# Reordering of the prologue: weight and x loads, the first conditioning and aggregated-bias matmuls, weight splits, and moving the LoRA low-part split to another engine

A Trainium2 kernel in raw Bass, reviewed for correctness before it was run.

## The reference

~~~python
import numpy as np
import jax
import jax.numpy as jnp
def _softmax(x, axis=-1):
    return jax.nn.softmax(x, axis=axis)
def _gelu(x):
    return jax.nn.gelu(x, approximate=True)
def _silu(x):
    return jax.nn.silu(x)
def _sigmoid(x):
    return jax.nn.sigmoid(x)
def _layernorm(x, axis=-1, eps=1e-05):
    m = jnp.mean(x, axis=axis, keepdims=True)
    v = jnp.var(x, axis=axis, keepdims=True)
    return (x - m) / jnp.sqrt(v + eps)
def _scatter_add(tgt, idx, src, axis=0):
    return tgt.at[idx].add(src)
def _segment_sum(src, seg, n):
    return jax.ops.segment_sum(src, seg, n)
kernel_name = 'mk_adaln_ffn_d1_seqx_r4_e15d12'
def setup_inputs(seed: int=0):
    np.random.seed(seed)
    _w = jnp.asarray
    def _rec_inputs():
        import jax
        import jax.numpy as jnp
        _rk = jax.random.key(seed)
        x = -0.000125 + 0.9999 * jax.random.normal(jax.random.fold_in(_rk, 1), (64, 64, 1024), jnp.float32)
        _lenS = 64 - jax.random.randint(jax.random.fold_in(_rk, 7), (64,), 0, max(1, 64 // 4) + 1, jnp.int32)
        _lenS2 = 64 - jax.random.randint(jax.random.fold_in(_rk, 8), (64,), 0, max(1, 64 // 4) + 1, jnp.int32)
        cond_128 = 0.0061147 + 1.02565 * jax.random.normal(jax.random.fold_in(_rk, 11), (64, 128), jnp.float32)
        return (x, cond_128)
    x, cond_128 = _rec_inputs()
    def _L0_cond_setup():
        import jax, jax.numpy as jnp
        import numpy as np
        K = 8
        T = 1.0
        D_EMBD = 128
        IN_C = 64
        OUT_C = 64
        BS = 32
        H = 1024
        HID = 128
        key = jax.random.key(seed)
        ks = jax.random.split(key, 10)
        s = lambda fan_in: 1.0 / np.sqrt(fan_in)
        return {'x': jax.random.normal(ks[0], (BS, IN_C, H), dtype=jnp.float32), 'embedding': jax.random.normal(ks[1], (BS, D_EMBD), dtype=jnp.float32), 'W0': jax.random.normal(ks[2], (D_EMBD, HID), dtype=jnp.float32) * s(D_EMBD), 'b0': jnp.zeros((HID,), dtype=jnp.float32), 'W1': jax.random.normal(ks[3], (HID, HID), dtype=jnp.float32) * s(HID), 'b1': jnp.zeros((HID,), dtype=jnp.float32), 'W2': jax.random.normal(ks[4], (HID, K), dtype=jnp.float32) * s(HID), 'b2': jnp.zeros((K,), dtype=jnp.float32), 'weight': jax.random.normal(ks[5], (K, OUT_C, IN_C, 1), dtype=jnp.float32) * s(IN_C), 'bias_k': jax.random.normal(ks[6], (K, OUT_C), dtype=jnp.float32) * 0.1}
    _L0_cond_all = _L0_cond_setup()
    _L0_cond_in = {k: v for k, v in _L0_cond_all.items() if k in ('W0', 'b0', 'W1', 'b1', 'W2', 'b2', 'weight', 'bias_k')}
    del _L0_cond_all
    def _L0_ffn_setup():
        import jax, jax.numpy as jnp
        import numpy as np
        RANKS = (8, 16, 32, 64)
        TOPK = 1
        SCALING = 1.0 / 4
        key = jax.random.key(seed)
        ks = jax.random.split(key, 7)
        D_IN, D_OUT, MAX_R, N_RANKS = (1024, 1024, 64, len(RANKS))
        B_, S_ = (4, 512)
        return {'hidden_states': jax.random.normal(ks[0], (B_, S_, D_IN), jnp.float32), 'W': jax.random.normal(ks[1], (D_OUT, D_IN), jnp.float32) * 0.02, 'b': jax.random.normal(ks[2], (D_OUT,), jnp.float32) * 0.02, 'A': jax.random.normal(ks[3], (MAX_R, D_IN), jnp.float32) * 0.02, 'B': jnp.zeros((D_OUT, MAX_R), jnp.float32) + jax.random.normal(ks[4], (D_OUT, MAX_R), jnp.float32) * 0.02, 'gate_w': jax.random.normal(ks[5], (N_RANKS, D_IN), jnp.float32) * 0.02, 'gate_b': jax.random.normal(ks[6], (N_RANKS,), jnp.float32) * 0.02}
    _L0_ffn_all = _L0_ffn_setup()
    _L0_ffn_in = {k: v for k, v in _L0_ffn_all.items() if k in ('W', 'b', 'A', 'B', 'gate_w', 'gate_b')}
    del _L0_ffn_all
    return {'x': x, 'cond_128': cond_128, 'L0_cond_W0': _L0_cond_in['W0'], 'L0_cond_b0': _L0_cond_in['b0'], 'L0_cond_W1': _L0_cond_in['W1'], 'L0_cond_b1': _L0_cond_in['b1'], 'L0_cond_W2': _L0_cond_in['W2'], 'L0_cond_b2': _L0_cond_in['b2'], 'L0_cond_weight': _L0_cond_in['weight'], 'L0_cond_bias_k': _L0_cond_in['bias_k'], 'L0_ffn_W': _L0_ffn_in['W'], 'L0_ffn_b': _L0_ffn_in['b'], 'L0_ffn_A': _L0_ffn_in['A'], 'L0_ffn_B': _L0_ffn_in['B'], 'L0_ffn_gate_w': _L0_ffn_in['gate_w'], 'L0_ffn_gate_b': _L0_ffn_in['gate_b']}
def reference(x, cond_128, L0_cond_W0, L0_cond_b0, L0_cond_W1, L0_cond_b1, L0_cond_W2, L0_cond_b2, L0_cond_weight, L0_cond_bias_k, L0_ffn_W, L0_ffn_b, L0_ffn_A, L0_ffn_B, L0_ffn_gate_w, L0_ffn_gate_b):
    import jax
    import jax.numpy as jnp
    def _L0_cond_ref(x, embedding, W0, b0, W1, b1, W2, b2, weight, bias_k):
        import jax, jax.numpy as jnp
        import numpy as np
        K = 8
        T = 1.0
        D_EMBD = 128
        IN_C = 64
        OUT_C = 64
        BS = 32
        H = 1024
        HID = 128
        h = jax.nn.gelu(embedding @ W0 + b0, approximate=False)
        h = jax.nn.gelu(h @ W1 + b1, approximate=False)
        att = jax.nn.softmax((h @ W2 + b2) / T, axis=-1)
        agg_w = jnp.einsum('bk,koi->boi', att, weight[..., 0])
        agg_b = att @ bias_k
        out = jnp.einsum('boi,bih->boh', agg_w, x) + agg_b[:, :, None]
        return out
    def _L0_ffn_ref(hidden_states, W, b, A, B, gate_w, gate_b):
        import jax, jax.numpy as jnp
        import numpy as np
        RANKS = (8, 16, 32, 64)
        TOPK = 1
        SCALING = 1.0 / 4
        bsz, seq, d_in = hidden_states.shape
        out = jnp.einsum('bsd,od->bso', hidden_states, W) + b
        x = hidden_states.reshape(-1, d_in)
        scores = x @ gate_w.T + gate_b
        probs = jax.nn.softmax(scores, axis=-1)
        routing_weights, selected = jax.lax.top_k(probs, TOPK)
        routing_weights = routing_weights / jnp.sum(routing_weights, axis=-1, keepdims=True)
        lora_outputs = jnp.stack([x @ A[:r, :].T @ B[:, :r].T for r in RANKS], axis=1)
        sel = jnp.take_along_axis(lora_outputs, selected[:, :, None], axis=1)
        final = jnp.sum(sel * routing_weights[:, :, None], axis=1)
        return out + final.reshape(bsz, seq, -1)
    x = x + _L0_ffn_ref(_L0_cond_ref(x, cond_128, L0_cond_W0, L0_cond_b0, L0_cond_W1, L0_cond_b1, L0_cond_W2, L0_cond_b2, L0_cond_weight, L0_cond_bias_k), L0_ffn_W, L0_ffn_b, L0_ffn_A, L0_ffn_B, L0_ffn_gate_w, L0_ffn_gate_b)
    return x
_drawn_inputs = setup_inputs
def setup_inputs(seed=0):
    import zlib
    import numpy as np
    out = dict(_drawn_inputs(seed))
    spreads = {'L0_cond_b0': (0.0, 0.8), 'L0_cond_b1': (0.0, 0.483), 'L0_cond_b2': (0.0, 0.445)}
    factors = {'L0_ffn_b': 2.883, 'L0_ffn_gate_w': 3.42, 'L0_ffn_gate_b': 8.0}
    for name, (base, spread) in spreads.items():
        noise = np.random.default_rng([zlib.crc32(name.encode()), seed]).standard_normal(out[name].shape)
        drawn = base * np.exp(spread * noise) if base else spread * noise
        out[name] = jnp.asarray(drawn.astype(out[name].dtype))
    for name, factor in factors.items():
        out[name] = (out[name] * factor).astype(out[name].dtype)
    return out
~~~

## The kernel before

This version passed the check below.

~~~python
from contextlib import ExitStack
import concourse.bass as bass
from concourse import mybir
F32 = mybir.dt.float32
F32R = mybir.dt.float32r
ALU = mybir.AluOpType
ACT = mybir.ActivationFunctionType
AX_X = mybir.AxisListType.X
P = 128
BANK = 512
RANKS = (8, 16, 32, 64)
def adaln_ffn(nc, x, layer0, layer12, b2, kernels, bias_k, wag, b, bt, gate_b, out):
    NB, C, H = x.shape
    O = b.shape[0]
    R = bt.shape[0]
    E = gate_b.shape[0]
    K = bias_k.shape[0]
    HID = layer0.shape[0]
    T = NB * C // P
    KC = H // P
    PAIRS = KC // 2
    RE = R + E
    NCOL = O + RE
    BANKS = 3
    CB = NCOL // BANKS
    UNROLL = 4
    ROW_BH, ROW_BL = 64, 96
    LAST_BANKS = (2, 0, 1)
    K_TRANSPOSE, K_LORA = 2, 4
    W_POOL = (0, 1, 3, 5, 7)
    assert P == 2 * C and HID == P and NB == C and KC == 8
    assert layer0.shape[1] == NB + HID + 1 and layer12.shape[1] == HID + K + 1 and wag.shape[1] == NCOL
    assert NCOL % (2 * BANKS) == 0 and CB <= BANK and O > (BANKS - 1) * CB
    assert len(RANKS) == E and RANKS[-1] == R == C and T % UNROLL == 0 and T * K <= BANK
    x_t = x.rearrange("(t b) c h -> t (b c) h", b=2)
    out_t = out.rearrange("(t b) c h -> t (b c) h", b=2)
    with ExitStack() as ctx:
        def sb(name, shape, dt=F32):
            return ctx.enter_context(nc.sbuf_tensor(name, shape, dt))
        def sem(name):
            return ctx.enter_context(nc.semaphore(name))
        xin = sb("xin", [P, UNROLL, H])
        wraw = sb("wraw", [P, KC, NCOL])
        ysum = wraw[:, 0:2, 0:H]
        xh = sb("xh", [P, 2, H], F32R)
        xl = sb("xl", [P, 2, H], F32R)
        bias_lo = sb("bias_lo", [P, 2, 2, P])
        hb = sb("hb", [P, 2, 2 * P])
        hh = sb("hh", [P, 2, KC, P], F32R)
        hl = sb("hl", [P, 2, KC, P], F32R)
        wth = sb("wth", [P, KC, NCOL], F32R)
        wtl = sb("wtl", [P, KC, NCOL], F32R)
        bt_h = sb("bt_h", [P, O], F32R)
        bt_l = sb("bt_l", [P, O], F32R)
        aggb = sb("aggb", [P, T, P])
        ident = sb("ident", [P, P])
        kern = sb("kern", [P, C, K])
        attp = sb("attp", [P, T, K])
        prod = sb("prod", [P, C, K])
        aggw = sb("aggw", [P, C])
        bd = sb("bd", [P, 2, 2 * P], F32R)
        gbias = sb("gbias", [P, RE])
        u = sb("u", [P, RE])
        pmax = sb("pmax", [P, E])
        um = sb("um", [P, R])
        usplit = sb("usplit", [P, 2 * R])
        ut_hl = sb("ut_hl", [P, P], F32R)
        ut_h1 = sb("ut_h1", [P, P], F32R)
        cw0 = sb("cw0", [P, NB + HID + 1])
        condt, w0, b0_col = cw0[:, 0:NB], cw0[:, NB:NB + HID], cw0[:, NB + HID:]
        cw12 = sb("cw12", [P, HID + K + 1])
        w1, w2, b1_col = cw12[:, 0:HID], cw12[:, HID:HID + K], cw12[:, HID + K:]
        b2r = sb("b2r", [NB, K])
        bk = sb("bk", [K, C])
        h1t = sb("h1t", [P, NB])
        h2t = sb("h2t", [P, NB])
        logit = sb("logit", [NB, K])
        expo = sb("expo", [NB, K])
        att = sb("att", [NB, K])
        sm = sb("sm", [NB, 4])
        warm = sb("warm", [1, 2])
        attt = sb("attt", [K, NB])
        aggbn = sb("aggbn", [NB, C])
        own = sb("own", [NB, 2, T])
        attd = sb("attd", [NB, 2 * T, K])
        ones = sb("ones", [NB, P])
        attbk = sb("attbk", [K, 4, C])
        own0 = sb("own0", [NB, 2, C])
        bt_raw = sb("bt_raw", [P, O])
        brow = sb("brow", [P, O])
        agg_scratch = nc.dram_tensor("agg_scratch", [NB, C], F32, kind="Internal").ap()
        p_out = ctx.enter_context(nc.psum_tensor("p_out", [P, 2, BANKS, BANK], F32))
        p_mix = ctx.enter_context(nc.psum_tensor("p_mix", [P, 2, BANK], F32))
        ps_h1 = p_out[:, 1, 0, 0:NB]
        ps_h2 = p_out[:, 1, 1, 0:NB]
        ps_logit = p_out[0:NB, 1, 0, P:P + K]
        ps_attp0 = p_out[:, 1, 1, P:P + K]
        ps_attt = p_out[0:K, 1, 2, 0:NB]
        ps_aggb0 = p_out[:, 1, 0, 2 * P:2 * P + 4 * C]
        ps_attp = p_out[:, 1, 1, 2 * P:2 * P + T * K]
        ps_aggbn = p_out[0:NB, 1, 2, P:P + C]
        s_ident = sem("s_ident")
        s_clear = sem("s_clear")
        s_cond0_in = sem("s_cond0_in")
        s_cond1_in = sem("s_cond1_in")
        s_cond2_in = sem("s_cond2_in")
        s_kern_in = sem("s_kern_in")
        s_bk_in = sem("s_bk_in")
        s_w_in = [sem(f"s_w_in{i}") for i in range(KC)]
        s_lora_in = sem("s_lora_in")
        s_gate_in = sem("s_gate_in")
        s_x_in = [sem(f"s_x_in{i}") for i in range(UNROLL)]
        s_stored = [sem(f"s_stored{i}") for i in range(2)]
        s_aggb_out = sem("s_aggb_out")
        s_aggb_in = sem("s_aggb_in")
        s_aggb0 = sem("s_aggb0")
        s_xl0 = sem("s_xl0")
        s_cond_mm = sem("s_cond_mm")
        s_gelu = sem("s_gelu")
        s_sm = sem("s_sm")
        s_exp = sem("s_exp")
        s_att = sem("s_att")
        s_attt = sem("s_attt")
        s_attd = sem("s_attd")
        s_attbk = sem("s_attbk")
        s_aggbn = sem("s_aggbn")
        s_attp = sem("s_attp")
        s_wt_hi = sem("s_wt_hi")
        s_wt_lo = sem("s_wt_lo")
        s_wt_pool = sem("s_wt_pool")
        s_bt_hi = sem("s_bt_hi")
        s_bt_lo = sem("s_bt_lo")
        s_prod = sem("s_prod")
        s_aggw = sem("s_aggw")
        s_xh = sem("s_xh")
        s_bdh = sem("s_bdh")
        s_xl = sem("s_xl")
        s_mix = sem("s_mix")
        s_bias = sem("s_bias")
        s_hb = sem("s_hb")
        s_hh = sem("s_hh")
        s_hl = sem("s_hl")
        s_main = sem("s_main")
        s_chain = sem("s_chain")
        s_um = sem("s_um")
        s_ut = sem("s_ut")
        s_utc = sem("s_utc")
        s_lora = sem("s_lora")
        s_y = sem("s_y")
        CHAIN = 4
        block = ctx.enter_context(nc.Block())
        def follows(i, j, n):
            return not isinstance(i, int) or i * UNROLL + j >= n
        def run(engine, step, first):
            for t in range(1, first):
                step(0, t)
            loops = (T - 2 - first) // UNROLL
            with engine.Fori(0, loops) as i:
                for j in range(first, first + UNROLL):
                    step(i, j)
            for t in range(first + loops * UNROLL, T - 1):
                step(t // UNROLL, t % UNROLL)
        def splits(i, j):
            return not isinstance(i, int) or i * UNROLL + j + 2 < T
        def bank_columns(n):
            return slice(n * CB, min((n + 1) * CB, O))
        @block.sync
        def _(sp):
            sp.dma_start(cw0[:, :], layer0).then_inc(s_cond0_in, 16)
            sp.dma_start(xin[:, 0, :], x_t[0]).then_inc(s_x_in[0], 16)
            sp.dma_start(b2r[:, :], b2.partition_broadcast(NB)).then_inc(s_cond2_in, 16)
            for h in (slice(0, C), slice(C, P)):
                sp.dma_start(kern[h, :, :], kernels).then_inc(s_kern_in, 16)
            sp.dma_start(bk[:, :], bias_k).then_inc(s_bk_in, 16)
            for k in range(KC):
                sp.dma_start(wraw[:, k, :], wag[k * P:(k + 1) * P, :]).then_inc(s_w_in[k], 16)
                if k == 2:
                    sp.dma_start(xin[:, 1, :], x_t[1]).then_inc(s_x_in[1], 16)
            sp.wait_ge(s_aggbn, 1)
            sp.dma_start(agg_scratch, aggbn[:, :]).then_inc(s_aggb_out, 16)
            sp.dma_start(xin[:, 2, :], x_t[2]).then_inc(s_x_in[2], 16)
            for h in (slice(0, R), slice(R, P)):
                sp.dma_start(bt_raw[h, :], bt).then_inc(s_lora_in, 16)
            sp.wait_ge(s_clear, 4)
            for r in (ROW_BH, ROW_BL):
                sp.dma_start(brow[r:r + 1, :], b.rearrange("(a o) -> a o", a=1)).then_inc(s_lora_in, 16)
            sp.dma_start(gbias[:, R:RE], gate_b.partition_broadcast(P)).then_inc(s_gate_in, 16)
            sp.wait_ge(s_aggb_out, 16)
            sp.dma_start(aggb[:, 2:, :].rearrange("p t n -> p (t n)"),
                         agg_scratch[4:, :].rearrange("b c -> (b c)").partition_broadcast(P)).then_inc(s_aggb_in, 16)
            sp.dma_start(xin[:, 3, :], x_t[3]).then_inc(s_x_in[3], 16)
            def store(i, j):
                sp.wait_ge(s_y, i * UNROLL + (j + 1))
                sp.dma_start(out_t[i * UNROLL + j], ysum[:, j % 2, :]).then_inc(s_stored[j % 2], 16)
            with sp.Fori(0, T // UNROLL - 1) as i:
                for j in range(UNROLL):
                    store(i, j)
                    sp.dma_start(xin[:, j, :], x_t[i * UNROLL + (j + UNROLL)]).then_inc(s_x_in[j], 16)
            for j in range(UNROLL - 1):
                store(T // UNROLL - 1, j)
            for m, n in enumerate(LAST_BANKS):
                cols = bank_columns(n)
                sp.wait_ge(s_y, T + m)
                sp.dma_start(out_t[T - 1][:, cols], ysum[:, (T - 1) % 2, cols]).then_inc(s_stored[(T - 1) % 2], 16)
            sp.wait_ge(s_stored[0], 16 * T // 2)
            sp.wait_ge(s_stored[1], 16 * (T // 2 + BANKS - 1))
        @block.gpsimd
        def _(pool):
            nc.gpsimd.memset(ident[:, :], 0.0).then_inc(s_ident, 1)
            nc.gpsimd.memset(own[:, :, :], 0.0).then_inc(s_ident, 1)
            nc.gpsimd.memset(own0[:, :, :], 0.0).then_inc(s_ident, 1)
            pool.wait_ge(s_ident, 3)
            nc.gpsimd.affine_select(out=ident[:, :], in_=ident[:, :], compare_op=ALU.not_equal, fill=1.0, base=0,
                                    pattern=[[-1, P]], channel_multiplier=1).then_inc(s_ident, 1)
            nc.gpsimd.affine_select(out=own[:, :, :], in_=own[:, :, :], compare_op=ALU.not_equal, fill=1.0, base=0,
                                    pattern=[[-1, 2], [-2, T]], channel_multiplier=1).then_inc(s_ident, 1)
            nc.gpsimd.affine_select(out=own0[:, :, :], in_=own0[:, :, :], compare_op=ALU.not_equal, fill=1.0, base=0,
                                    pattern=[[-1, 2], [0, C]], channel_multiplier=1).then_inc(s_ident, 1)
            nc.gpsimd.memset(gbias[:, :], 0.0).then_inc(s_clear, 1)
            nc.gpsimd.memset(brow[:, :], 0.0).then_inc(s_clear, 1)
            nc.gpsimd.memset(bd[:, :, :].bitcast(F32), 0.0).then_inc(s_clear, 1)
            nc.gpsimd.memset(ut_h1[:, :].bitcast(F32), 1.0).then_inc(s_clear, 1)
            def x_lo(t):
                pool.wait_ge(s_xh, t + 1)
                nc.gpsimd.tensor_tensor(xl[:, t % 2, :], xin[:, t, :], xh[:, t % 2, :].bitcast(F32),
                                        ALU.subtract).then_inc(s_xl0, 1)
            def w_lo(k):
                pool.wait_ge(s_wt_hi, k + 1)
                nc.gpsimd.tensor_tensor(wtl[:, k, :], wraw[:, k, :], wth[:, k, :].bitcast(F32),
                                        ALU.subtract).then_inc(s_wt_pool, 1)
            x_lo(0)
            pool.wait_ge(s_ident, 6)
            pool.wait_ge(s_att, 1)
            nc.gpsimd.tensor_tensor(attd[:, :, :],
                                    own[:, :, :].rearrange("p d t -> p (d t)").unsqueeze(2).broadcast_to([NB, 2 * T, K]),
                                    att[:, :].unsqueeze(1).broadcast_to([NB, 2 * T, K]), ALU.mult).then_inc(s_attd, 1)
            w_lo(W_POOL[0])
            w_lo(W_POOL[1])
            x_lo(1)
            for k in W_POOL[2:]:
                w_lo(k)
            x_lo(2)
        @block.scalar
        def _(act):
            act.wait_ge(s_sm, 1)
            nc.scalar.activation(warm[:, 1:2], warm[:, 0:1], ACT.Gelu)
            act.dma_start(cw12[:, :], layer12).then_inc(s_cond1_in, 16)
            def w_hi(k):
                act.wait_ge(s_w_in[k], 16)
                nc.scalar.activation(wth[:, k, :], wraw[:, k, :], ACT.Copy).then_inc(s_wt_hi, 1)
            def x_hi(i, j):
                act.wait_ge(s_x_in[j % UNROLL], i * 16 + 16 * (j // UNROLL + 1))
                if follows(i, j, 2):
                    act.wait_ge(s_mix, i * PAIRS * UNROLL + PAIRS * (j - 1))
                nc.scalar.activation(xh[:, j % 2, :], xin[:, j % UNROLL, :], ACT.Copy).then_inc(s_xh, 1)
            def bd_hi(i, j):
                act.wait_ge(s_aggw, i * UNROLL + (j + 1))
                nc.scalar.activation(bd[0:C, j % 2, 0:C], aggw[0:C, :], ACT.Copy)
                nc.scalar.activation(bd[C:P, j % 2, C:P], aggw[C:P, :], ACT.Copy).then_inc(s_bdh, 1)
            def hidden_hi(i, j, g):
                act.wait_ge(s_hb, i * PAIRS * UNROLL + (PAIRS * j + g + 1))
                if g == 0 and follows(i, j, 2):
                    act.wait_ge(s_main, i * UNROLL + (j - 1))
                dst = hh[:, j % 2, 2 * g:2 * g + 2, :].rearrange("p k n -> p (k n)")
                nc.scalar.activation(dst, hb[:, g % 2, :], ACT.Copy).then_inc(s_hh, 1)
            def u_transposed(i, j):
                act.wait_ge(s_ut, i * UNROLL + (j + 1))
                if follows(i, j, 1):
                    act.wait_ge(s_lora, i * UNROLL + j)
                src = p_mix[:, 0, 0:P]
                nc.scalar.activation(ut_hl[:, :], src, ACT.Copy)
                nc.scalar.activation(ut_h1[0:R, :], src[0:R, :], ACT.Copy).then_inc(s_utc, 1)
            act.wait_ge(s_cond0_in, 16)
            act.wait_ge(s_cond_mm, 1)
            nc.scalar.activation(h1t[:, :], ps_h1, ACT.Gelu, bias=b0_col).then_inc(s_gelu, 1)
            act.wait_ge(s_cond1_in, 16)
            act.wait_ge(s_cond_mm, 2)
            nc.scalar.activation(h2t[:, :], ps_h2, ACT.Gelu, bias=b1_col).then_inc(s_gelu, 1)
            nc.scalar.activation(warm[:, 1:2], warm[:, 0:1], ACT.Exp)
            act.wait_ge(s_sm, 4)
            nc.scalar.activation(expo[:, :], logit[:, :], ACT.Exp, bias=sm[:, 1:2],
                                 accum_out=sm[:, 2:3]).then_inc(s_exp, 1)
            w_hi(0)
            w_hi(1)
            act.wait_ge(s_clear, 4)
            bd_hi(0, 0)
            w_hi(2)
            hidden_hi(0, 0, 0)
            hidden_hi(0, 0, 1)
            act.wait_ge(s_xh, 1)
            x_hi(0, 1)
            hidden_hi(0, 0, 2)
            hidden_hi(0, 0, 3)
            w_hi(3)
            w_hi(4)
            bd_hi(0, 1)
            for k in range(5, KC):
                w_hi(k)
            x_hi(0, 2)
            for g in range(PAIRS):
                hidden_hi(0, 1, g)
                if g == 1:
                    bd_hi(0, 2)
            act.wait_ge(s_lora_in, 16 * 4)
            nc.scalar.activation(bt_h[:, :], bt_raw[:, :], ACT.Copy).then_inc(s_bt_hi, 1)
            nc.scalar.activation(bt_l[R:P, :], brow[R:P, :], ACT.Copy).then_inc(s_bt_hi, 1)
            def step(i, j):
                hidden_hi(i, j + 1, 0)
                u_transposed(i, j - 1)
                if splits(i, j):
                    x_hi(i, j + 2)
                    bd_hi(i, j + 2)
                for g in range(1, PAIRS):
                    hidden_hi(i, j + 1, g)
            run(act, step, 2)
            u_transposed(0, T - 2)
            u_transposed(0, T - 1)
        @block.vector
        def _(dve):
            def w_lo(k):
                dve.wait_ge(s_wt_hi, k + 1)
                nc.vector.tensor_tensor(wtl[:, k, :], wraw[:, k, :], wth[:, k, :].bitcast(F32),
                                        ALU.subtract).then_inc(s_wt_lo, 1)
            def mixing_weights(i, j, weights=None):
                t = i * UNROLL + j
                weights = attp[:, t, :] if weights is None else weights
                nc.vector.tensor_tensor(prod[:, :, :], kern[:, :, :], weights.unsqueeze(1).broadcast_to([P, C, K]),
                                        ALU.mult).then_inc(s_prod, 1)
                dve.wait_ge(s_prod, t + 1)
                nc.vector.reduce_sum(aggw[:, :], prod[:, :, :], AX_X).then_inc(s_aggw, 1)
            def bd_lo(i, j):
                dve.wait_ge(s_bdh, i * UNROLL + (j + 1))
                for h in (slice(0, C), slice(C, P)):
                    last = nc.vector.tensor_tensor(bd[h, j % 2, P + h.start:P + h.stop], aggw[h, :],
                                                   bd[h, j % 2, h].bitcast(F32), ALU.subtract)
                last.then_inc(s_xl, 1)
            def x_lo(i, j):
                dve.wait_ge(s_xh, i * UNROLL + (j + 1))
                nc.vector.tensor_tensor(xl[:, j % 2, :], xin[:, j % UNROLL, :], xh[:, j % 2, :].bitcast(F32),
                                        ALU.subtract)
            def hidden(i, j, g):
                done = i * PAIRS * UNROLL + (PAIRS * j + g + 1)
                dve.wait_ge(s_mix, done)
                bias = aggb[:, i * UNROLL + j, :].unsqueeze(1).broadcast_to([P, 2, P])
                pair = p_mix[:, g % 2, :].rearrange("p (k a n) -> p a k n", k=2, a=2)
                nc.vector.tensor_tensor(bias_lo[:, g % 2, :, :], pair[:, 1], bias, ALU.add).then_inc(s_bias, 1)
                dve.wait_ge(s_bias, done)
                nc.vector.tensor_tensor(hb[:, g % 2, :].rearrange("p (k n) -> p k n", k=2), pair[:, 0],
                                        bias_lo[:, g % 2, :, :], ALU.add).then_inc(s_hb, 1)
            def hidden_lo(i, j, g):
                dve.wait_ge(s_hh, i * PAIRS * UNROLL + (PAIRS * j + g + 1))
                hs = hh[:, j % 2, 2 * g:2 * g + 2, :].rearrange("p k n -> p (k n)")
                ls = hl[:, j % 2, 2 * g:2 * g + 2, :].rearrange("p k n -> p (k n)")
                nc.vector.tensor_tensor(ls, hb[:, g % 2, :], hs.bitcast(F32), ALU.subtract).then_inc(s_hl, 1)
            def residual(i, j):
                dve.wait_ge(s_lora, i * UNROLL + (j + 1))
                if follows(i, j, 2):
                    dve.wait_ge(s_stored[j % 2], i * 16 * (UNROLL // 2) + 16 * (j // 2))
                full = (BANKS - 1) * CB
                nc.vector.tensor_tensor(ysum[:, j % 2, 0:full].rearrange("p (a n) -> p a n", n=CB),
                                        p_out[:, j % 2, 0:BANKS - 1, 0:CB],
                                        xin[:, j % UNROLL, 0:full].rearrange("p (a n) -> p a n", n=CB), ALU.add)
                nc.vector.tensor_tensor(ysum[:, j % 2, full:O], p_out[:, j % 2, BANKS - 1, 0:O - full],
                                        xin[:, j % UNROLL, full:O], ALU.add).then_inc(s_y, 1)
            def last_residual():
                q, slot = (T - 1) % 2, (T - 1) % UNROLL
                dve.wait_ge(s_stored[q], 16 * (T // 2 - 1))
                for m, n in enumerate(LAST_BANKS):
                    cols = bank_columns(n)
                    dve.wait_ge(s_lora, T + m)
                    nc.vector.tensor_tensor(ysum[:, q, cols], p_out[:, q, n, 0:cols.stop - cols.start],
                                            xin[:, slot, cols], ALU.add).then_inc(s_y, 1)
            def route(i, j):
                done = i * CHAIN * UNROLL + CHAIN * j
                dve.wait_ge(s_main, i * UNROLL + (j + 1))
                nc.vector.tensor_tensor(u[:, :], p_out[:, j % 2, BANKS - 1, CB - RE:CB], gbias[:, :],
                                        ALU.add).then_inc(s_chain, 1)
                dve.wait_ge(s_chain, done + 1)
                for e in range(1, E):
                    last = nc.vector.reduce_max(pmax[:, e:e + 1], u[:, R:R + e + 1], AX_X)
                last.then_inc(s_chain, 1)
                dve.wait_ge(s_chain, done + 2)
                nc.vector.tensor_copy(um[:, 0:RANKS[0]], u[:, 0:RANKS[0]])
                for e in range(1, E):
                    cols = slice(RANKS[e - 1], RANKS[e])
                    before = u[:, R:R + 1] if e == 1 else pmax[:, e - 1:e]
                    last = nc.vector.scalar_tensor_tensor(
                        out=um[:, cols], in0=before.broadcast_to([P, RANKS[e] - RANKS[e - 1]]),
                        scalar=pmax[:, E - 1:E], in1=u[:, cols], op0=ALU.is_lt, op1=ALU.mult)
                last.then_inc(s_chain, 1)
                dve.wait_ge(s_chain, done + 3)
                if follows(i, j, 1):
                    dve.wait_ge(s_ut, i * UNROLL + j)
                nc.vector.tensor_copy(usplit[:, 0:R].bitcast(F32R), um[:, :]).then_inc(s_chain, 1)
                dve.wait_ge(s_chain, done + 4)
                nc.vector.tensor_tensor(usplit[:, R:2 * R], um[:, :], usplit[:, 0:R], ALU.subtract).then_inc(s_um, 1)
            nc.vector.memset(warm[:, :], 0.0).then_inc(s_sm, 1)
            nc.vector.memset(ones[:, :], 1.0)
            dve.wait_ge(s_x_in[0], 16)
            nc.vector.tensor_copy(xh[:, 0, :], xin[:, 0, :]).then_inc(s_xh, 1)
            dve.wait_ge(s_cond2_in, 16)
            dve.wait_ge(s_cond_mm, 3)
            nc.vector.tensor_tensor(logit[:, :], ps_logit, b2r[:, :], ALU.add).then_inc(s_sm, 1)
            dve.wait_ge(s_sm, 2)
            nc.vector.reduce_max(sm[:, 0:1], logit[:, :], AX_X).then_inc(s_sm, 1)
            dve.wait_ge(s_sm, 3)
            nc.vector.tensor_scalar_mul(sm[:, 1:2], sm[:, 0:1], -1.0).then_inc(s_sm, 1)
            dve.wait_ge(s_exp, 1)
            nc.vector.reciprocal(sm[:, 3:4], sm[:, 2:3]).then_inc(s_sm, 1)
            dve.wait_ge(s_sm, 5)
            nc.vector.tensor_scalar(att[:, :], expo[:, :], sm[:, 3:4], None, ALU.mult).then_inc(s_att, 1)
            dve.wait_ge(s_kern_in, 16 * 2)
            dve.wait_ge(s_cond_mm, 4)
            mixing_weights(0, 0, ps_attp0)
            dve.wait_ge(s_cond_mm, 5)
            dve.wait_ge(s_bk_in, 16)
            nc.vector.tensor_tensor(attbk[:, :, :], ps_attt[:, 0:4].unsqueeze(2).broadcast_to([K, 4, C]),
                                    bk[:, :].unsqueeze(1).broadcast_to([K, 4, C]), ALU.mult).then_inc(s_attbk, 1)
            nc.vector.tensor_copy(attt[:, :], ps_attt).then_inc(s_attt, 1)
            bd_lo(0, 0)
            dve.wait_ge(s_cond_mm, 6)
            nc.vector.tensor_copy(aggb[:, 0:2, :].rearrange("p t n -> p (t n)"), ps_aggb0).then_inc(s_aggb0, 1)
            dve.wait_ge(s_aggb0, 1)
            hidden(0, 0, 0)
            hidden(0, 0, 1)
            hidden_lo(0, 0, 0)
            hidden_lo(0, 0, 1)
            hidden(0, 0, 2)
            hidden(0, 0, 3)
            dve.wait_ge(s_cond_mm, 7)
            nc.vector.tensor_copy(aggbn[:, :], ps_aggbn).then_inc(s_aggbn, 1)
            hidden_lo(0, 0, 2)
            hidden_lo(0, 0, 3)
            w_lo(2)
            dve.wait_ge(s_cond_mm, 8)
            nc.vector.tensor_copy(attp[:, :, :].rearrange("p t k -> p (t k)"), ps_attp).then_inc(s_attp, 1)
            dve.wait_ge(s_attp, 1)
            mixing_weights(0, 1)
            w_lo(4)
            bd_lo(0, 1)
            w_lo(6)
            hidden(0, 1, 0)
            hidden(0, 1, 1)
            hidden_lo(0, 1, 0)
            mixing_weights(0, 2)
            hidden_lo(0, 1, 1)
            hidden(0, 1, 2)
            hidden(0, 1, 3)
            bd_lo(0, 2)
            hidden_lo(0, 1, 2)
            hidden_lo(0, 1, 3)
            dve.wait_ge(s_bt_hi, 1)
            nc.vector.tensor_tensor(bt_l[0:R, :], bt_raw[0:R, :], bt_h[0:R, :].bitcast(F32),
                                    ALU.subtract).then_inc(s_bt_lo, 1)
            dve.wait_ge(s_bt_hi, 2)
            nc.vector.tensor_tensor(bt_l[ROW_BL:ROW_BL + 1, :], brow[ROW_BL:ROW_BL + 1, :],
                                    bt_l[ROW_BL:ROW_BL + 1, :].bitcast(F32), ALU.subtract).then_inc(s_bt_lo, 1)
            dve.wait_ge(s_gate_in, 16)
            dve.wait_ge(s_aggb_in, 16)
            def step(i, j):
                route(i, j - 1)
                hidden(i, j + 1, 0)
                if splits(i, j):
                    mixing_weights(i, j + 2)
                hidden_lo(i, j + 1, 0)
                hidden(i, j + 1, 1)
                if splits(i, j):
                    x_lo(i, j + 2)
                    bd_lo(i, j + 2)
                hidden_lo(i, j + 1, 1)
                hidden(i, j + 1, 2)
                residual(i, j - 1)
                hidden_lo(i, j + 1, 2)
                hidden(i, j + 1, 3)
                hidden_lo(i, j + 1, 3)
            run(dve, step, 3)
            route(0, T - 2)
            residual(0, T - 2)
            route(0, T - 1)
            last_residual()
        @block.tensor
        def _(pe):
            def mix(i, j, k):
                g, q = k // 2, j % 2
                if k == 0:
                    pe.wait_ge(s_xl, i * UNROLL + (j + 1))
                if k == 0 and not follows(i, j, 3):
                    pe.wait_ge(s_xl0, j + 1)
                if k % 2 == 0 and (g >= 2 or follows(i, j, 1)):
                    pe.wait_ge(s_hb, i * PAIRS * UNROLL + (PAIRS * j + g - 1))
                if k == 4 and follows(i, j, 2):
                    pe.wait_ge(s_utc, i * UNROLL + (j - 1))
                cols = slice(k * P, (k + 1) * P)
                at = k % 2 * 2 * P
                nc.tensor.matmul(p_mix[:, g % 2, at:at + 2 * P], xh[:, q, cols], bd[:, q, :], start=True, stop=False)
                last = nc.tensor.matmul(p_mix[:, g % 2, at:at + P], xl[:, q, cols], bd[:, q, 0:P],
                                        start=False, stop=True)
                if k % 2 == 1:
                    last.then_inc(s_mix, 1)
            def main(i, j, k, bank_range=range(BANKS)):
                q = j % 2
                for m, (h, w) in enumerate(((hh, wth), (hh, wtl), (hl, wth))):
                    for n in bank_range:
                        last = nc.tensor.matmul(p_out[:, q, n, 0:CB], h[:, q, k, :], w[:, k, n * CB:(n + 1) * CB],
                                                start=k == 0 and m == 0, stop=k == KC - 1 and m == 2)
                if k == KC - 1 and BANKS - 1 in bank_range:
                    last.then_inc(s_main, 1)
            def transpose_u(i, j):
                pe.wait_ge(s_um, i * UNROLL + (j + 1))
                nc.tensor.transpose(p_mix[:, 0, 0:P], usplit[:, :], ident[:, :]).then_inc(s_ut, 1)
            def lora(i, j, bank_range=range(BANKS)):
                pe.wait_ge(s_utc, i * UNROLL + (j + 1))
                for n in bank_range:
                    cols = bank_columns(n)
                    o = p_out[:, j % 2, n, 0:cols.stop - cols.start]
                    nc.tensor.matmul(o, ut_hl[:, :], bt_h[:, cols], start=False, stop=False, skip_group_check=True)
                    last = nc.tensor.matmul(o, ut_h1[:, :], bt_l[:, cols], start=False, stop=True,
                                            skip_group_check=True)
                last.then_inc(s_lora, 1)
            pe.wait_ge(s_cond0_in, 16)
            nc.tensor.matmul(ps_h1, w0, condt, start=True, stop=True).then_inc(s_cond_mm, 1)
            pe.wait_ge(s_gelu, 1)
            pe.wait_ge(s_cond1_in, 16)
            nc.tensor.matmul(ps_h2, w1, h1t[:, :], start=True, stop=True).then_inc(s_cond_mm, 1)
            pe.wait_ge(s_gelu, 2)
            nc.tensor.matmul(ps_logit, h2t[:, :], w2, start=True, stop=True).then_inc(s_cond_mm, 1)
            pe.wait_ge(s_ident, 6)
            pe.wait_ge(s_att, 1)
            nc.tensor.matmul(ps_attp0, own0[:, :, :].rearrange("b d c -> b (d c)"), att[:, :],
                             start=True, stop=True).then_inc(s_cond_mm, 1)
            nc.tensor.transpose(ps_attt, att[:, :], ident[0:NB, 0:NB]).then_inc(s_cond_mm, 1)
            pe.wait_ge(s_attbk, 1)
            nc.tensor.matmul(ps_aggb0, ones[0:K, :], attbk[:, :, :].rearrange("k b c -> k (b c)"),
                             start=True, stop=True).then_inc(s_cond_mm, 1)
            for k in range(KC // 2):
                mix(0, 0, k)
            pe.wait_ge(s_attt, 1)
            nc.tensor.matmul(ps_aggbn, attt[:, :], bk[:, :], start=True, stop=True).then_inc(s_cond_mm, 1)
            pe.wait_ge(s_attd, 1)
            for d in range(2):
                last = nc.tensor.matmul(ps_attp[d * C:(d + 1) * C, :], ones[:, 0:C],
                                        attd[:, d * T:(d + 1) * T, :].rearrange("b t k -> b (t k)"),
                                        start=True, stop=True)
            last.then_inc(s_cond_mm, 1)
            for k in range(KC):
                if k < 2:
                    mix(0, 0, KC // 2 + 2 * k)
                    mix(0, 0, KC // 2 + 2 * k + 1)
                if k >= KC // 2:
                    mix(0, 1, 2 * k - KC)
                    mix(0, 1, 2 * k - KC + 1)
                if k % 2 == 0:
                    pe.wait_ge(s_hl, k // 2 + 1)
                pe.wait_ge(s_wt_hi, k + 1)
                if k in W_POOL:
                    pe.wait_ge(s_wt_pool, W_POOL.index(k) + 1)
                else:
                    pe.wait_ge(s_wt_lo, k + 1 - sum(c < k for c in W_POOL))
                main(0, 0, k)
            pe.wait_ge(s_aggbn, 1)
            pe.wait_ge(s_attp, 1)
            def step(i, j):
                for k in range(KC):
                    mix(i, j + 1, k)
                    if k % 2 == 0:
                        pe.wait_ge(s_hl, i * PAIRS * UNROLL + (PAIRS * j + k // 2 + 1))
                    if k == 0 and follows(i, j, 2):
                        pe.wait_ge(s_y, i * UNROLL + (j - 1))
                    main(i, j, k)
                    if k == K_TRANSPOSE:
                        pe.wait_ge(s_hb, i * PAIRS * UNROLL + (PAIRS * j + PAIRS + 1))
                        transpose_u(i, j - 1)
                    if k == K_LORA and not follows(i, j, 2):
                        pe.wait_ge(s_bt_lo, 2)
                    if k == K_LORA:
                        lora(i, j - 1)
            run(pe, step, 2)
            pe.wait_ge(s_y, T - 2)
            for m, n in enumerate(LAST_BANKS):
                for k in range(KC):
                    if m == 0 and k % 2 == 0:
                        pe.wait_ge(s_hl, PAIRS * (T - 1) + k // 2 + 1)
                    main(0, T - 1, k, (n,))
                if m == 0:
                    transpose_u(0, T - 2)
                if m == 1:
                    lora(0, T - 2)
            pe.wait_ge(s_utc, T - 1)
            transpose_u(0, T - 1)
            for n in LAST_BANKS:
                lora(0, T - 1, (n,))
def kernel(**inputs):
    import numpy as np
    import concourse.bacc as bacc
    from concourse.bass_utils import run_bass_kernel_spmd
    layer = {name: inputs[f"L0_cond_{name}"] for name in ("W0", "b0", "W1", "b1", "W2", "b2", "weight", "bias_k")}
    ffn = {name: inputs[f"L0_ffn_{name}"] for name in ("W", "b", "A", "B", "gate_w", "gate_b")}
    laid_out = {
        "x": inputs["x"],
        "layer0": np.concatenate([inputs["cond_128"].T, layer["W0"], layer["b0"][:, None]], axis=1),
        "layer12": np.concatenate([layer["W1"], layer["W2"], layer["b1"][:, None]], axis=1),
        "b2": layer["b2"],
        "kernels": np.transpose(layer["weight"][..., 0], (2, 1, 0)),
        "bias_k": layer["bias_k"],
        "wag": np.concatenate([ffn["W"].T, ffn["A"].T, ffn["gate_w"].T], axis=1),
        "b": ffn["b"],
        "bt": ffn["B"].T,
        "gate_b": ffn["gate_b"],
    }
    nc = bacc.Bacc("TRN2", target_bir_lowering=False, num_devices=1)
    arrays, args = {}, []
    for name, a in laid_out.items():
        a = np.ascontiguousarray(a)
        arrays[f"in_{name}"] = a
        args.append(nc.dram_tensor(f"in_{name}", a.shape, mybir.dt.from_np(a.dtype), kind="ExternalInput").ap())
    shape = inputs["x"].shape
    args.append(nc.dram_tensor("out_0", shape, F32, kind="ExternalOutput").ap())
    adaln_ffn(nc, *args)
    result = run_bass_kernel_spmd(nc, [arrays], core_ids=[0])
    return result.results[0]["out_0"]
~~~

## The change

The change shortens the prologue, up to the first steady-state step. The aggregated bias for the first two tiles is computed and copied out in two halves, so that the first tile's hidden values can start earlier. The bias-scratch store is issued before the last two weight slabs, and weight splits are interleaved differently with hidden splits on the Scalar and Vector engines and with `x_lo(1)` on GpSimd. The low part of `bt_l` moves from the Vector engine to GpSimd, and the wait for the broadcast bias moves behind the first `route`.

~~~diff
--- before.py
+++ after.py
@@ -173,12 +173,13 @@
                 sp.dma_start(kern[h, :, :], kernels).then_inc(s_kern_in, 16)
             sp.dma_start(bk[:, :], bias_k).then_inc(s_bk_in, 16)
             for k in range(KC):
                 sp.dma_start(wraw[:, k, :], wag[k * P:(k + 1) * P, :]).then_inc(s_w_in[k], 16)
-                if k == 2:
+                if k == 4:
                     sp.dma_start(xin[:, 1, :], x_t[1]).then_inc(s_x_in[1], 16)
-            sp.wait_ge(s_aggbn, 1)
-            sp.dma_start(agg_scratch, aggbn[:, :]).then_inc(s_aggb_out, 16)
+                if k == 5:
+                    sp.wait_ge(s_aggbn, 1)
+                    sp.dma_start(agg_scratch, aggbn[:, :]).then_inc(s_aggb_out, 16)
             sp.dma_start(xin[:, 2, :], x_t[2]).then_inc(s_x_in[2], 16)
             for h in (slice(0, R), slice(R, P)):
                 sp.dma_start(bt_raw[h, :], bt).then_inc(s_lora_in, 16)
             sp.wait_ge(s_clear, 4)
@@ -235,12 +236,19 @@
                                     own[:, :, :].rearrange("p d t -> p (d t)").unsqueeze(2).broadcast_to([NB, 2 * T, K]),
                                     att[:, :].unsqueeze(1).broadcast_to([NB, 2 * T, K]), ALU.mult).then_inc(s_attd, 1)
             w_lo(W_POOL[0])
             w_lo(W_POOL[1])
+            w_lo(W_POOL[2])
             x_lo(1)
-            for k in W_POOL[2:]:
-                w_lo(k)
+            w_lo(W_POOL[3])
+            w_lo(W_POOL[4])
             x_lo(2)
+            pool.wait_ge(s_bt_hi, 1)
+            nc.gpsimd.tensor_tensor(bt_l[0:R, :], bt_raw[0:R, :], bt_h[0:R, :].bitcast(F32),
+                                    ALU.subtract).then_inc(s_bt_lo, 1)
+            pool.wait_ge(s_bt_hi, 2)
+            nc.gpsimd.tensor_tensor(bt_l[ROW_BL:ROW_BL + 1, :], brow[ROW_BL:ROW_BL + 1, :],
+                                    bt_l[ROW_BL:ROW_BL + 1, :].bitcast(F32), ALU.subtract).then_inc(s_bt_lo, 1)
         @block.scalar
         def _(act):
             act.wait_ge(s_sm, 1)
             nc.scalar.activation(warm[:, 1:2], warm[:, 0:1], ACT.Gelu)
@@ -280,31 +288,33 @@
             act.wait_ge(s_sm, 4)
             nc.scalar.activation(expo[:, :], logit[:, :], ACT.Exp, bias=sm[:, 1:2],
                                  accum_out=sm[:, 2:3]).then_inc(s_exp, 1)
             w_hi(0)
-            w_hi(1)
             act.wait_ge(s_clear, 4)
             bd_hi(0, 0)
+            w_hi(1)
             w_hi(2)
             hidden_hi(0, 0, 0)
             hidden_hi(0, 0, 1)
+            w_hi(3)
+            w_hi(4)
+            hidden_hi(0, 0, 2)
             act.wait_ge(s_xh, 1)
             x_hi(0, 1)
-            hidden_hi(0, 0, 2)
             hidden_hi(0, 0, 3)
-            w_hi(3)
-            w_hi(4)
+            w_hi(5)
+            w_hi(6)
             bd_hi(0, 1)
-            for k in range(5, KC):
-                w_hi(k)
+            w_hi(7)
             x_hi(0, 2)
-            for g in range(PAIRS):
-                hidden_hi(0, 1, g)
-                if g == 1:
-                    bd_hi(0, 2)
+            hidden_hi(0, 1, 0)
+            hidden_hi(0, 1, 1)
+            bd_hi(0, 2)
             act.wait_ge(s_lora_in, 16 * 4)
             nc.scalar.activation(bt_h[:, :], bt_raw[:, :], ACT.Copy).then_inc(s_bt_hi, 1)
+            hidden_hi(0, 1, 2)
             nc.scalar.activation(bt_l[R:P, :], brow[R:P, :], ACT.Copy).then_inc(s_bt_hi, 1)
+            hidden_hi(0, 1, 3)
             def step(i, j):
                 hidden_hi(i, j + 1, 0)
                 u_transposed(i, j - 1)
                 if splits(i, j):
@@ -418,28 +428,30 @@
                                     bk[:, :].unsqueeze(1).broadcast_to([K, 4, C]), ALU.mult).then_inc(s_attbk, 1)
             nc.vector.tensor_copy(attt[:, :], ps_attt).then_inc(s_attt, 1)
             bd_lo(0, 0)
             dve.wait_ge(s_cond_mm, 6)
-            nc.vector.tensor_copy(aggb[:, 0:2, :].rearrange("p t n -> p (t n)"), ps_aggb0).then_inc(s_aggb0, 1)
+            nc.vector.tensor_copy(aggb[:, 0, :], ps_aggb0[:, 0:P]).then_inc(s_aggb0, 1)
             dve.wait_ge(s_aggb0, 1)
             hidden(0, 0, 0)
             hidden(0, 0, 1)
             hidden_lo(0, 0, 0)
             hidden_lo(0, 0, 1)
+            dve.wait_ge(s_cond_mm, 7)
+            nc.vector.tensor_copy(aggbn[:, :], ps_aggbn).then_inc(s_aggbn, 1)
+            w_lo(2)
             hidden(0, 0, 2)
             hidden(0, 0, 3)
-            dve.wait_ge(s_cond_mm, 7)
-            nc.vector.tensor_copy(aggbn[:, :], ps_aggbn).then_inc(s_aggbn, 1)
             hidden_lo(0, 0, 2)
             hidden_lo(0, 0, 3)
-            w_lo(2)
-            dve.wait_ge(s_cond_mm, 8)
+            dve.wait_ge(s_cond_mm, 9)
             nc.vector.tensor_copy(attp[:, :, :].rearrange("p t k -> p (t k)"), ps_attp).then_inc(s_attp, 1)
+            nc.vector.tensor_copy(aggb[:, 1, :], ps_aggb0[:, P:2 * P]).then_inc(s_aggb0, 1)
             dve.wait_ge(s_attp, 1)
             mixing_weights(0, 1)
             w_lo(4)
             bd_lo(0, 1)
             w_lo(6)
+            dve.wait_ge(s_aggb0, 2)
             hidden(0, 1, 0)
             hidden(0, 1, 1)
             hidden_lo(0, 1, 0)
             mixing_weights(0, 2)
@@ -448,18 +460,13 @@
             hidden(0, 1, 3)
             bd_lo(0, 2)
             hidden_lo(0, 1, 2)
             hidden_lo(0, 1, 3)
-            dve.wait_ge(s_bt_hi, 1)
-            nc.vector.tensor_tensor(bt_l[0:R, :], bt_raw[0:R, :], bt_h[0:R, :].bitcast(F32),
-                                    ALU.subtract).then_inc(s_bt_lo, 1)
-            dve.wait_ge(s_bt_hi, 2)
-            nc.vector.tensor_tensor(bt_l[ROW_BL:ROW_BL + 1, :], brow[ROW_BL:ROW_BL + 1, :],
-                                    bt_l[ROW_BL:ROW_BL + 1, :].bitcast(F32), ALU.subtract).then_inc(s_bt_lo, 1)
             dve.wait_ge(s_gate_in, 16)
-            dve.wait_ge(s_aggb_in, 16)
             def step(i, j):
                 route(i, j - 1)
+                if not follows(i, j, 2):
+                    dve.wait_ge(s_aggb_in, 16)
                 hidden(i, j + 1, 0)
                 if splits(i, j):
                     mixing_weights(i, j + 2)
                 hidden_lo(i, j + 1, 0)
@@ -529,35 +536,40 @@
             nc.tensor.matmul(ps_attp0, own0[:, :, :].rearrange("b d c -> b (d c)"), att[:, :],
                              start=True, stop=True).then_inc(s_cond_mm, 1)
             nc.tensor.transpose(ps_attt, att[:, :], ident[0:NB, 0:NB]).then_inc(s_cond_mm, 1)
             pe.wait_ge(s_attbk, 1)
-            nc.tensor.matmul(ps_aggb0, ones[0:K, :], attbk[:, :, :].rearrange("k b c -> k (b c)"),
-                             start=True, stop=True).then_inc(s_cond_mm, 1)
-            for k in range(KC // 2):
-                mix(0, 0, k)
-            pe.wait_ge(s_attt, 1)
-            nc.tensor.matmul(ps_aggbn, attt[:, :], bk[:, :], start=True, stop=True).then_inc(s_cond_mm, 1)
+            for d in range(2):
+                nc.tensor.matmul(ps_aggb0[:, d * P:(d + 1) * P], ones[0:K, :],
+                                 attbk[:, 2 * d:2 * d + 2, :].rearrange("k b c -> k (b c)"),
+                                 start=True, stop=True).then_inc(s_cond_mm, 1)
+                if d == 0:
+                    for k in range(KC // 2):
+                        mix(0, 0, k)
+                    pe.wait_ge(s_attt, 1)
+                    nc.tensor.matmul(ps_aggbn, attt[:, :], bk[:, :], start=True, stop=True).then_inc(s_cond_mm, 1)
             pe.wait_ge(s_attd, 1)
             for d in range(2):
                 last = nc.tensor.matmul(ps_attp[d * C:(d + 1) * C, :], ones[:, 0:C],
                                         attd[:, d * T:(d + 1) * T, :].rearrange("b t k -> b (t k)"),
                                         start=True, stop=True)
             last.then_inc(s_cond_mm, 1)
+            for k in range(KC // 2, KC):
+                mix(0, 0, k)
             for k in range(KC):
-                if k < 2:
-                    mix(0, 0, KC // 2 + 2 * k)
-                    mix(0, 0, KC // 2 + 2 * k + 1)
-                if k >= KC // 2:
-                    mix(0, 1, 2 * k - KC)
-                    mix(0, 1, 2 * k - KC + 1)
+                if k > KC // 2:
+                    mix(0, 1, 2 * (k - KC // 2 - 1))
+                    mix(0, 1, 2 * (k - KC // 2 - 1) + 1)
                 if k % 2 == 0:
                     pe.wait_ge(s_hl, k // 2 + 1)
                 pe.wait_ge(s_wt_hi, k + 1)
                 if k in W_POOL:
                     pe.wait_ge(s_wt_pool, W_POOL.index(k) + 1)
                 else:
                     pe.wait_ge(s_wt_lo, k + 1 - sum(c < k for c in W_POOL))
                 main(0, 0, k)
+            mix(0, 1, KC - 2)
+            mix(0, 1, KC - 1)
+            pe.wait_ge(s_aggb0, 2)
             pe.wait_ge(s_aggbn, 1)
             pe.wait_ge(s_attp, 1)
             def step(i, j):
                 for k in range(KC):
~~~

## The check

The check is the build for the chip, then a run in the instruction-level simulator with its race detector on. The run must end, and the outputs must be finite and agree with the reference within bounds. The ways it can end:

A. it passes
B. a data race: two accesses to the same memory (SBUF, PSUM or DRAM) that nothing orders, a PSUM bank conflict among them
C. a semaphore race: a wait that different increments can meet, or an increment or clear that is not ordered with a wait and can change what the wait sees
D. deadlock or hang: instructions wait on each other for ever, whether the build finds the cycle, the simulator stops, or the run times out
E. NaN or inf turns up in an output or on the way
F. wrong values: finite, but they differ from the reference by more than the check allows
G. a read of memory that was never written or still holds another tile's data, or an access out of bounds
H. the build refuses the kernel: no space, an operand or instruction that the hardware rules do not allow, or a check of the builder such as low-precision accumulation
I. the chip stops the program with an error

## The review, before the run

Sizes: T=32, KC=8, PAIRS=4, CB=364. `p_out` takes banks 0–5 and `p_mix` banks 6–7. `ps_aggb0` is bank 3, columns 256–511, all partitions.

**Bank 3, the riskiest place.** The old code filled `ps_aggb0` with one matmul. The new loop writes columns 256–383 at d=0 (`s_cond_mm` 6) and columns 384–511 at d=1 (`s_cond_mm` 8). Vector waits for 6 and runs `tensor_copy(aggb[:, 0, :], ps_aggb0[:, 0:P])`, which reads bank 3 and raises `s_aggb0` to 1.

From the `s_attbk` wait on, before d=1, PE waits only for the following:
- `s_attbk` 1.
- `s_xl` 1 and `s_xl0` 1, inside `mix(0, 0, 0)`.
- `s_attt` 1.

`mix(0,0,0..3)` never waits on `s_hb`, because g is below 2 and `follows(0,0,1)` is false. On Vector, the attbk, attt and `bd_lo(0, 0)` instructions behind `s_attbk`, `s_attt` and `s_xl` all precede the copy. `s_xl0` is raised on GpSimd after `s_xh` 1, also earlier. Nothing therefore orders the Vector read of bank 3 with the PE write of the same bank and partitions. The added `pe.wait_ge(s_aggb0, 2)` comes only after `main(0,0)`.

The columns are disjoint. The Trainium skill's "PSUM — Partial Sum Buffer" page says the hazard covers bank and quadrant, disjoint columns included, and must be guarded by semaphore. By likely timing the copy finishes while PE does eight mix matmuls, so a check of actual overlap might miss it. A check of ordering would not. The old code orders every PSUM bank it shares between engines, for example bank 4 through `s_attbk`, bank 5 through `s_attt`, and `p_mix` through `s_hb` and `s_utc`.

**Other PSUM.** `aggbn` is read from bank 5 after 7, while PE goes on to banks 3 and 4. `attp` and the second half of `aggb` are read after 9, and banks 3–5 are rewritten only after `s_aggbn`, `s_attp` and `s_aggb0` 2. Starting the d=1 group clears written-bits but keeps the first half's data.

**Counts.** `s_cond_mm` runs h1 1, h2 2, logit 3, attp0 4, attt 5, aggb d0 6, aggbn 7, aggb d1 8, attp 9. The waits match. `s_wt_pool` follows W_POOL (0,1,3,5,7) and `s_wt_lo` follows 2,4,6. Both match the waits before `main`. `s_bt_lo` now has GpSimd as its only source and reaches 2.

**Deadlock.**
- SP holds slabs 6 and 7 until `s_aggbn`. Of Scalar's splits, Vector reaches that copy needing only `w_hi(0..2)`, `bd_hi(0,0)` and two hidden splits, and nothing else on the way needs slabs 6 and 7, so no cycle forms.
- `bd_lo(0,1)` needs `w_hi(6)`, which arrives after `s_aggbn`, already raised.
- `mix(0,1,0)` at k=5 needs `s_xl` 2, `s_xl0` 2 and `s_hb` 3. All three are reachable.
- `mix(0,1,4)` and `mix(0,1,6)` need `s_hb` 5 and 6, fed by mixes at k=5 and k=6.
- `hidden_hi(0,1,2)` now sits behind `s_lora_in`, which depends only on SP and `s_clear`.

**Buffer reuse.** `xh[0]` and `bd[0]` are rewritten after `s_mix` 4. `xl[0]` follows through `s_xh` 3. Each `hb` slot is rewritten after its `hidden_lo`. `ysum` over `wraw` is safe through `s_lora`.

**`bt_l`.** GpSimd waits for `s_bt_hi` 1 and then 2, and PE waits for `s_bt_lo` 2 at K_LORA of the first step. The F32R output matches GpSimd's existing `x_lo`, and no operand is in PSUM.

**`aggb`.** `s_aggb_in` is awaited in step(0,1) before `hidden(0,2,0)`, the first reader of `aggb[:, 2:]`. The DMA there and the copy of `aggb[:, 1]` touch disjoint SBUF bytes.

**Values.** The attbk slices `2*d:2*d+2` give tiles 0 and 1 the right batches, and the arithmetic is otherwise the same. Nothing unwritten is read.

Least trust: the first-half copy of `ps_aggb0` against the second-half matmul.

Chances: A 0.25, B 0.67, C 0.02, D 0.02, E 0.005, F 0.015, G 0.005, H 0.01, I 0.005.

Forecast: B

## The result

The version failed with a data race.

~~~text
PsumBankConflict: PSUM bank conflict (core 0): DVE READ(p_out) and the earlier PE WRITE(p_out) both use PSUM bank 3, partitions 0-31, and nothing orders them: the earlier instruction is PE instruction #16 and engine DVE is only synchronized with PE instructions through #6. Two engines may not access one 2048-byte PSUM bank within the same 32-partition quadrant at the same time, reads included and whether or not their bytes overlap (here partitions 0-127 on PE and 0-127 on DVE): the bank is one single-ported RAM per partition and the hardware does not arbitrate. On trn2 the NEFF runs to completion and NRT reports TRAINIUM_NC_ERROR_TYPE_PSUM_COLLISION (NRT_EXEC_COMPLETED_WITH_ERR, code 1004), a colliding read can return corrupted data and a colliding Activation or DVE write is mostly dropped; measured for every pairing of a PE write, an Activation read or write and a DVE read or write in one block, clean across quadrants and across banks. Order the two with a semaphore wait, or put them on different banks. (neuron-cc's scheduler fences such pairs, in a pass concourse does not run; Tile serializes the accesses to each PSUM bank.)
Prior Instruction I-1264 :  PE Matmult out=[dt.float32@p_out_set+1920:[[3072, 128], [1, 128]]] in=[dt.float32@attbk_set+128:[[256, 8], [1, 128]], dt.float32@ones_set:[[128, 8], [1, 128]]] start_tensor_calc=True stop_tensor_calc=True tile_size=(32, 128) tile_position=(0, 0)  update:S[s_cond_mm]++1
Current Instruction I-477 : DVE TensorCopy wait:S[s_cond_mm]>=6 out=[dt.float32@aggb_set:[[4096, 128], [1, 128]]] in=[dt.float32@p_out_set+1792:[[3072, 128], [1, 128]]]  update:S[s_aggb0]++1
~~~

## The repair

A later version passed the same check. Against the failing version:

~~~diff
--- before.py
+++ after.py
@@ -96,7 +96,7 @@
         ps_logit = p_out[0:NB, 1, 0, P:P + K]
         ps_attp0 = p_out[:, 1, 1, P:P + K]
         ps_attt = p_out[0:K, 1, 2, 0:NB]
-        ps_aggb0 = p_out[:, 1, 0, 2 * P:2 * P + 4 * C]
+        ps_aggb = (p_out[:, 1, 0, 2 * P:3 * P], p_out[:, 1, 1, 3 * P:4 * P])
         ps_attp = p_out[:, 1, 1, 2 * P:2 * P + T * K]
         ps_aggbn = p_out[0:NB, 1, 2, P:P + C]
         s_ident = sem("s_ident")
@@ -246,6 +246,7 @@
             nc.gpsimd.tensor_tensor(bt_l[0:R, :], bt_raw[0:R, :], bt_h[0:R, :].bitcast(F32),
                                     ALU.subtract).then_inc(s_bt_lo, 1)
             pool.wait_ge(s_bt_hi, 2)
+            pool.wait_ge(s_bt_lo, 1)
             nc.gpsimd.tensor_tensor(bt_l[ROW_BL:ROW_BL + 1, :], brow[ROW_BL:ROW_BL + 1, :],
                                     bt_l[ROW_BL:ROW_BL + 1, :].bitcast(F32), ALU.subtract).then_inc(s_bt_lo, 1)
         @block.scalar
@@ -429,7 +430,7 @@
             nc.vector.tensor_copy(attt[:, :], ps_attt).then_inc(s_attt, 1)
             bd_lo(0, 0)
             dve.wait_ge(s_cond_mm, 6)
-            nc.vector.tensor_copy(aggb[:, 0, :], ps_aggb0[:, 0:P]).then_inc(s_aggb0, 1)
+            nc.vector.tensor_copy(aggb[:, 0, :], ps_aggb[0]).then_inc(s_aggb0, 1)
             dve.wait_ge(s_aggb0, 1)
             hidden(0, 0, 0)
             hidden(0, 0, 1)
@@ -444,7 +445,7 @@
             hidden_lo(0, 0, 3)
             dve.wait_ge(s_cond_mm, 9)
             nc.vector.tensor_copy(attp[:, :, :].rearrange("p t k -> p (t k)"), ps_attp).then_inc(s_attp, 1)
-            nc.vector.tensor_copy(aggb[:, 1, :], ps_aggb0[:, P:2 * P]).then_inc(s_aggb0, 1)
+            nc.vector.tensor_copy(aggb[:, 1, :], ps_aggb[1]).then_inc(s_aggb0, 1)
             dve.wait_ge(s_attp, 1)
             mixing_weights(0, 1)
             w_lo(4)
@@ -538,7 +539,7 @@
             nc.tensor.transpose(ps_attt, att[:, :], ident[0:NB, 0:NB]).then_inc(s_cond_mm, 1)
             pe.wait_ge(s_attbk, 1)
             for d in range(2):
-                nc.tensor.matmul(ps_aggb0[:, d * P:(d + 1) * P], ones[0:K, :],
+                nc.tensor.matmul(ps_aggb[d], ones[0:K, :],
                                  attbk[:, 2 * d:2 * d + 2, :].rearrange("k b c -> k (b c)"),
                                  start=True, stop=True).then_inc(s_cond_mm, 1)
                 if d == 0:
~~~

## Which parts matter

Each of these was run through the same check:

- only the part of the repair at lines 249 to 249 (from `nc.gpsimd.tensor_tensor(bt_l[ROW_BL:ROW_BL + 1, :], brow[ROW_BL:ROW_BL`) of the failing version: failed with a data race, as before
- the repair without its part at lines 249 to 249 (from `nc.gpsimd.tensor_tensor(bt_l[ROW_BL:ROW_BL + 1, :], brow[ROW_BL:ROW_BL`) of the failing version: failed with a data race ("RaceCondition: Serialization hazard (Pool instruction with Q7 core 6 reading SBUF partitions 96-111 then Pool instruction with Q7 core 0 reading SBUF partitions 96-111): the earlier instruction is Pool instruction #24 and engine Pool is only synchronized with Pool instructions through #22 when the current instruction issues; two Q7 cores both reading, or both writing, the same 16 SBUF partitions at the same time can corrupt data and hang the Pool engine (seen on trn2 hardware). Make the Pool engine wait for the earlier instruction's completion before it ")

## Why

**The first fault.** `ps_aggb0` is `p_out[:, 1, 0, 2 * P:2 * P + 4 * C]`, which is columns 256–511 of bank 3. Before the change one matmul filled it and Vector then read it. The change writes the halves at two moments, with `ps_aggb0[:, d * P:(d + 1) * P]`, and lets Vector read the first half as soon as that half is written.

Counting PE matmuls from one:
- h1, h2, logit, attp0 and attt are #1–#5.
- The d=0 half is #6 and raises `s_cond_mm` to 6.
- `mix(0, 0, 0..3)` gives two matmuls each, #7–#14.
- `ps_aggbn` is #15, and the d=1 half is #16.

Vector waits with `dve.wait_ge(s_cond_mm, 6)`, so it knows PE only through #6, and reads with `nc.vector.tensor_copy(aggb[:, 0, :], ps_aggb0[:, 0:P])`. Before #16 PE waits on `s_xl`, `s_xl0` and `s_attt`. Vector's part in all of these precedes that copy. The wait `pe.wait_ge(s_aggb0, 2)` comes after all of `main(0, 0, k)`, too late for #16. Hence "only synchronized with PE instructions through #6". The addresses agree: 1792 is 3·512+256, and 1920 is 128 further. The columns are disjoint, but the rule goes by bank and quadrant.

**The second fault.** The change also moved the two `bt_l` subtractions to GpSimd. With only the bank part of the repair, the check reports a Q7 hazard on partitions 96–111: core 6, then core 0. The later instruction is the one-row subtraction at `ROW_BL` = 96. The earlier one cannot be the `bt_l[0:R]` subtraction, which covers partitions 0–63. The nearest earlier full-width instruction is `x_lo(2)`. That is inferred, because a plain count of the printed Pool calls gives 19 for it while the tool says #24.

**What the repair does.** The tuple `ps_aggb` puts the d=1 half in bank 4, so #16 no longer touches the bank that Vector is reading. Vector's earlier bank 4 read, of `ps_attp0`, is ordered by `s_attbk`. Its next ones follow `s_cond_mm` 9. The added `pool.wait_ge(s_bt_lo, 1)` makes GpSimd wait for the preceding Pool instruction to complete. The runs of parts show that both are needed: the Pool wait alone fails as before, and the bank part alone fails on the Q7 hazard. Both remove real conflicts and do not merely hide them.

**A doubt about the repair's layout.** T·K is 32·8 = 256, so `ps_attp` covers columns 256–511 of bank 4. The new `ps_aggb[1]` is columns 384–511 of the same bank. PE writes it, then writes `ps_attp` over it with `start=True`, and only then does Vector, after `s_cond_mm` 9, copy `aggb[:, 1, :]`. By the code, tile 1 then gets attention weights in place of its bias. The repaired version passed, so the bounds did not catch this. No run shows how large the error is.

**A smaller repair (not run).** Keep the old `ps_aggb0`, put `pe.wait_ge(s_aggb0, 1)` before the d=1 matmul, and keep the Pool wait. Of PE, Vector's copy and the waits ahead of it need nothing beyond `s_cond_mm` 6, which PE raised earlier, so no cycle forms. The two halves also stay clear of `ps_attp`.

## On a chip

Yes, whenever the accesses meet in time: the Trainium skill's "PSUM — Partial Sum Buffer" page measures `PSUM_COLLISION`, status 1004 and wrong data in colliding reads for a TensorE write against a VectorE read in one bank and quadrant, disjoint columns included. For the Pool hazard the tool message says corrupted data and a hung Pool engine were seen on trn2 hardware. Whether this kernel's timing would make either pair overlap on a chip is not shown.

## The review in hindsight

The forecast was right, and so was the cause. The deciding step was to list every PE wait from `s_attbk` up to the d=1 matmul and to show that Vector's part in each comes ahead of the copy, and then to apply the bank-and-quadrant rule despite the disjoint columns.

One guess finds no support in the message: "By likely timing the copy finishes while PE does eight mix matmuls". The message lists the PE write as the earlier access. It does not show times, so whether the two overlapped stays open.

The real flaw is the `bt_l` paragraph. It closes the moved subtractions after checking `s_bt_hi`, `s_bt_lo`, the dtype and the absence of PSUM operands. It does not ask whether consecutive GpSimd instructions are ordered. The part run shows a second race there. The lines that pointed to it are `bt_l[ROW_BL:ROW_BL + 1, :]`, a one-row operand at partition 96, coming after the full-width `x_lo(2)` with no wait that covers its completion. The skill's GPSIMD page says that consecutive Pool instructions are no barrier between the Q7 cores, though its stated case is a write followed by a read.

## What to carry to other kernels

When one PSUM fill is split so that a reader can start on the first part, check that the second write waits for that reader, or goes to a bank and quadrant that no other engine is touching then, in columns that nothing rewrites before they are read. A semaphore from the writer to the reader orders only one direction, and disjoint columns of one bank do not help.

When work moves from Vector to GpSimd, check each pair of Pool instructions whose partition ranges differ. Program order does not hold the Q7 cores apart, and a narrow operand after a full-width one may need a wait on the completion of the Pool instruction before it.
